# A change to a kernel

A Trainium2 kernel in raw Bass. Each change is traced through the code before it is run; then its result is given, and at the end why.

## The reference

~~~python
import numpy as np
import jax
import jax.numpy as jnp
def _softmax(x, axis=-1):
    return jax.nn.softmax(x, axis=axis)
def _gelu(x):
    return jax.nn.gelu(x, approximate=True)
def _silu(x):
    return jax.nn.silu(x)
def _sigmoid(x):
    return jax.nn.sigmoid(x)
def _layernorm(x, axis=-1, eps=1e-05):
    m = jnp.mean(x, axis=axis, keepdims=True)
    v = jnp.var(x, axis=axis, keepdims=True)
    return (x - m) / jnp.sqrt(v + eps)
def _scatter_add(tgt, idx, src, axis=0):
    return tgt.at[idx].add(src)
def _segment_sum(src, seg, n):
    return jax.ops.segment_sum(src, seg, n)
kernel_name = 'mk_rec_standalone_d1_rec_r8_7edb0b'
def setup_inputs(seed: int=0):
    np.random.seed(seed)
    _w = jnp.asarray
    def _rec_inputs():
        import jax
        import jax.numpy as jnp
        _rk = jax.random.key(seed)
        r_x = -0.000520686 + 1.00062 * jax.random.normal(jax.random.fold_in(_rk, 1), (512, 2, 1024), jnp.float32)
        return r_x
    r_x = _rec_inputs()
    def _L0_rec_setup():
        import jax, jax.numpy as jnp
        import numpy as np
        B, L, D, F = (1024, 2, 1024, 4096)
        key = jax.random.key(seed)
        k1, k2, k3 = jax.random.split(key, 3)
        scale = 1.0 / np.sqrt(D)
        x = jax.random.normal(k1, (B, L, D), dtype=jnp.float32)
        W_enc = jax.random.normal(k2, (L, D, F), dtype=jnp.float32) * scale
        b_enc = jnp.zeros((F,), dtype=jnp.float32)
        W_dec = jax.random.normal(k3, (L, F, D), dtype=jnp.float32) * scale
        b_dec = jnp.zeros((L, D), dtype=jnp.float32)
        return {'x': x, 'W_enc': W_enc, 'b_enc': b_enc, 'W_dec': W_dec, 'b_dec': b_dec}
    _L0_rec_all = _L0_rec_setup()
    _L0_rec_in = {k: v for k, v in _L0_rec_all.items() if k in ('W_enc', 'b_enc', 'W_dec', 'b_dec')}
    del _L0_rec_all
    return {'r_x': r_x, 'L0_rec_W_enc': _L0_rec_in['W_enc'], 'L0_rec_b_enc': _L0_rec_in['b_enc'], 'L0_rec_W_dec': _L0_rec_in['W_dec'], 'L0_rec_b_dec': _L0_rec_in['b_dec']}
def reference(r_x, L0_rec_W_enc, L0_rec_b_enc, L0_rec_W_dec, L0_rec_b_dec):
    import jax
    import jax.numpy as jnp
    def _L0_rec_ref(x, W_enc, b_enc, W_dec, b_dec):
        import jax, jax.numpy as jnp
        import numpy as np
        B, L, D, F = (1024, 2, 1024, 4096)
        f = jax.nn.relu(jnp.einsum('bld,ldf->bf', x, W_enc) + b_enc)
        x_hat = jnp.einsum('bf,lfd->bld', f, W_dec) + b_dec
        return x_hat
    y = _L0_rec_ref(r_x, L0_rec_W_enc, L0_rec_b_enc, L0_rec_W_dec, L0_rec_b_dec)
    return y
_drawn_inputs = setup_inputs
def setup_inputs(seed=0):
    import zlib
    import numpy as np
    out = dict(_drawn_inputs(seed))
    spreads = {'L0_rec_b_enc': (0.0, 0.1), 'L0_rec_b_dec': (0.0, 0.1)}
    factors = {}
    for name, (base, spread) in spreads.items():
        noise = np.random.default_rng([zlib.crc32(name.encode()), seed]).standard_normal(out[name].shape)
        drawn = base * np.exp(spread * noise) if base else spread * noise
        out[name] = jnp.asarray(drawn.astype(out[name].dtype))
    for name, factor in factors.items():
        out[name] = (out[name] * factor).astype(out[name].dtype)
    return out
~~~

## The kernel

This version passes the check below. Lines that stand in the diff are not repeated here, as marked.

~~~python
from contextlib import ExitStack
import concourse.bass as bass
from concourse import mybir
def autoencoder_kernel(nc, xT, w_enc, b_enc, w_dec, b_dec, outT):
    F32 = mybir.dt.float32
    F32R = mybir.dt.float32r
    ACT = mybir.ActivationFunctionType
    ALU = mybir.AluOpType
    P = 128
    K, B = xT.shape
    LAYERS, F, D = w_dec.shape
    HB = B // 2
    C = 512
    PAIRS = 8
    RAW = 4
    WARM = 12
    assert LAYERS == 2 and K == 2 * PAIRS * P and B == 512 and D == 2 * C and F == 8 * C
    RUNS = [("enc1", True, [0, 1, 2, 3], 0), ("enc2", False, [0, 1, 2, 3], 0), ("dec1", False, [0, 1], 0),
            ("dec2", True, [0, 1], 0), ("dec3", True, [1, 0], PAIRS), ("dec4", False, [1, 0], PAIRS)]
# ... lines 20 to 39 stand in the diff
             "dec4": [(False, 2), (False, 3), (False, 4)],
# ... lines 41 to 52 stand in the diff
    TILE_STEP = [1, 2, 3, 4, 5, 5, 6, 6]
# ... lines 54 to 60 stand in the diff
            FORMS_AT.setdefault(form_step(r, i), []).append((r, i))
    w_enc = w_enc.rearrange("l d f -> (l d) f").rearrange("(i p h) f -> i h p f", h=2, p=P)
    x_pairs = xT.rearrange("(i p h) b -> p i h b", h=2, p=P)
    with ExitStack() as ctx:
        def sbuf(name, shape, dt=F32):
            return ctx.enter_context(nc.sbuf_tensor(name, shape, dt))
        def sem(name):
            return ctx.enter_context(nc.semaphore(name))
        place = sbuf("place", [P, 76, HB])
        forms = sbuf("forms", [P, PAIRS, 2, 4, HB], F32R)
        w_raw = sbuf("w_raw", [P, RAW, 4 * C])
        w_split = sbuf("w_split", [P, 2, 2, 2, 2 * C], F32R)
        s_sum = sbuf("s_sum", [P, 2, HB])
        ident = sbuf("ident", [P, P])
        zeros = sbuf("zeros", [P, C], mybir.dt.bfloat16)
        b_enc_sb = sbuf("b_enc_sb", [P, F // P])
# ... lines 77 to 87 stand in the diff
        w_sums_done = sem("w_sums_done")
        hi_done = sem("hi_done")
        lo_done = sem("lo_done")
        form_begun = sem("form_begun")
        form_summed = sem("form_summed")
        form_hi = sem("form_hi")
        form_lo = sem("form_lo")
        multiplied = sem("multiplied")
        copied = sem("copied")
        summed = sem("summed")
        folded = sem("folded")
        transposed = sem("transposed")
        tile_out = sem("tile_out")
        tail_out = [sem("tail_out_act"), sem("tail_out_dve")]
        stored = sem("stored")
        T_PLACE = 72
        X_PLACE = [56, 60, 64, 68, 0, 4, T_PLACE, 48]
        X_AGAIN = 0
        def pair_place(r, i):
            if r < 2:
                return (X_AGAIN if r == 1 and i == PAIRS - 1 else X_PLACE[i]), 2
            q = i + RUNS[r][3]
            return (q // 4) * 16 + (q % 4) * 2, 8
        def whole(block):
            return place[:, block:block + 4, :].rearrange("p (m h) b -> p m (h b)", m=2)
        def out_place(n):
            _, kind, _, c, _ = CHUNKS[n]
            if kind in ("enc1", "enc2"):
                a, b = 8 * (1 + 2 * c), 8 * (2 + 2 * c)
                return a, b, a + 4, b + 4
            if c == 0:
                return 64, T_PLACE, 20, 68
# ... lines 120 to 125 stand in the diff
        def split(s, q, part):
            n = 2 if q == 0 or FOUR[s] else 1
            return w_split[:, s % 2, q, part, 0:n * C]
        def banks(p):
            return sums[:, 2 * p:2 * p + 2, :]
        def form_counts(r, i):
            return r * PAIRS + i + 1
        block = ctx.enter_context(nc.Block())
# ... lines 134 to 141 stand in the diff
                else:
                    row = (i // 4) * 8 * P + (i % 4) * P
                    top, low = w_dec[c, row:row + P, :], w_dec[c, row + 4 * P:row + 5 * P, :]
                if s >= RAW:
                    sp.wait_ge(lo_done, 2 * (s - RAW + 1))
                if four:
                    sp.dma_start(w_pos(s, 0, 2), top).then_inc(w_loaded[s % RAW], 16)
                    sp.dma_start(w_pos(s, 2, 2), low).then_inc(w_loaded[s % RAW], 16)
                else:
                    sp.dma_start(w_pos(s, 0), top[:, C:2 * C]).then_inc(w_loaded[s % RAW], 16)
                    sp.dma_start(w_pos(s, 1, 2), low).then_inc(w_loaded[s % RAW], 16)
            def load_x(i, block, loaded):
                sp.dma_start(whole(block), x_pairs[:, i, :, :]).then_inc(loaded, 16)
            def store(e):
                for t in range(8):
                    if e == 1:
                        sp.wait_ge(tile_out, 32 + t + 1)
                    else:
                        sp.wait_ge(tail_out[t % 2], t // 2 + 1)
# ... lines 161 to 183 stand in the diff
                    load_x(PAIRS - 1, X_AGAIN, x_loaded[PAIRS])
            store(1)
            store(0)
            sp.wait_ge(stored, 16 * 16)
        @block.gpsimd
        def _(pool):
            nc.gpsimd.memset(ident[:], 0.0).then_inc(ident_set, 1)
# ... lines 191 to 203 stand in the diff
                y11, y12, y21, y22 = out_place(n)
                pool.wait_ge(copied, COPIED[n + 1])
                fold(y11, U2)
                pool.wait_ge(summed, SUMMED[n + 1])
                fold(U3, V_PLACE)
                fold(y21, V_PLACE)
                pool.wait_ge(folded, FOLDED[n] + 48)
                fold(y12, U3)
                fold(y22, U3)
        @block.scalar
# ... lines 214 to 222 stand in the diff
                n = 2 if q == 0 or FOUR[s] else 1
                nc.scalar.copy(split(s, q, 0), w_pos(s, 2 * q, n)).then_inc(hi_done, 1)
            def form_his(r, i):
                at, kh = pair_place(r, i)
                if r < 2:
                    act.wait_ge(x_loaded[PAIRS if r == 1 and i == PAIRS - 1 else i], 16)
                else:
# ... lines 230 to 235 stand in the diff
                    act.wait_ge(form_summed, form_counts(r, i))
                    nc.scalar.copy(forms[:, i, 0, 1:4:2, :], s_sum[:]).then_inc(form_hi, 1)
                else:
                    nc.scalar.copy(forms[:, i, 0, 1, :], place[:, at + kh, :]).then_inc(form_hi, 1)
                    act.wait_ge(form_summed, form_counts(r, i))
                    nc.scalar.copy(forms[:, i, 0, 0:3:2, :], s_sum[:]).then_inc(form_hi, 1)
            def copy_out(n, k):
                kind = CHUNKS[n][1]
# ... lines 244 to 249 stand in the diff
                    dst, p = [(y22, 0), (y11, 1), (y12, 2)][k]
                    if n == 8:
                        act.wait_ge(transposed, 32)
                    else:
                        act.wait_ge(form_lo, form_counts(3, 3))
                else:
                    dst, p = [(U2, 0), (U3, 1)][k]
# ... lines 257 to 263 stand in the diff
            def tile(t):
                c, j = t // 8, t % 8
                act.wait_ge(transposed, t + 1)
                src = sums[:, 6 + t % 2, :]
                if c < 4:
                    if t == 0:
                        act.wait_ge(bias_loaded, 32)
                        act.wait_ge(form_lo, form_counts(1, PAIRS - 1))
                    at = 16 * c + 2 * j
                    col = c * 8 + j
                    nc.scalar.activation(place[:, at:at + 2, :], src, ACT.Relu,
                                         bias=b_enc_sb[:, col:col + 1]).then_inc(tile_out, 1)
                else:
                    if t == 32:
                        act.wait_ge(form_lo, form_counts(5, PAIRS - 1))
                    at = OUT_PLACE + 16 + 2 * j
# ... lines 280 to 304 stand in the diff
                for r, i in FORMS_AT.get(s, ()):
# ... lines 306 to 312 stand in the diff
                    tile(32 + j)
            for j in range(0, 8, 2):
                act.wait_ge(transposed, 40 + j + 1)
                at = OUT_PLACE + 2 * j
                nc.scalar.activation(place[:, at:at + 2, :], sums[:, TAIL_BANK[j], :], ACT.Identity,
                                     bias=b_dec_sb[:, j:j + 1]).then_inc(tail_out[0], 1)
        @block.vector
        def _(dve):
            def add(out, a, b, op=ALU.add):
# ... lines 322 to 339 stand in the diff
                n = 2 if q == 0 or FOUR[s] else 1
                add(split(s, q, 1), w_pos(s, 2 * q, n), split(s, q, 0).bitcast(F32),
                    ALU.subtract).then_inc(lo_done, 1)
            def form_sums(r, i):
                at, kh = pair_place(r, i)
                if r < 2:
                    dve.wait_ge(x_loaded[PAIRS if r == 1 and i == PAIRS - 1 else i], 16)
                else:
                    dve.wait_ge(tile_out, 16 if r < 4 else 32)
                if r or i:
                    dve.wait_ge(form_lo, form_counts(r, i) - 1)
                if RUNS[r][1]:
                    add(s_sum[:, 0, :], place[:, at + kh + 1, :], place[:, at + 1, :],
                        ALU.subtract).then_inc(form_begun, 1)
                    dve.wait_ge(form_begun, form_counts(r, i))
                    add(s_sum[:, 1, :], s_sum[:, 0, :], place[:, at, :]).then_inc(form_summed, 1)
                else:
                    add(s_sum[:], place[:, at:at + kh + 1:kh, :], place[:, at + 1:at + kh + 2:kh, :],
                        ALU.subtract).then_inc(form_begun, 1)
                    dve.wait_ge(form_begun, form_counts(r, i))
                    add(s_sum[:, 1, :], s_sum[:, 1, :], s_sum[:, 0, :],
                        ALU.subtract).then_inc(form_summed, 1)
            def form_lo_direct(r, i):
                at, kh = pair_place(r, i)
                dve.wait_ge(form_hi, 2 * form_counts(r, i) - 1)
                if RUNS[r][1]:
                    add(forms[:, i, 1, 0:3:2, :], place[:, at:at + kh + 2:kh + 1, :],
                        forms[:, i, 0, 0:3:2, :].bitcast(F32), ALU.subtract)
                else:
                    add(forms[:, i, 1, 1, :], place[:, at + kh, :],
                        forms[:, i, 0, 1, :].bitcast(F32), ALU.subtract)
            def form_lo_sums(r, i):
                dve.wait_ge(form_hi, 2 * form_counts(r, i))
                which = slice(1, 4, 2) if RUNS[r][1] else slice(0, 3, 2)
                dve.wait_ge(form_summed, form_counts(r, i))
                add(forms[:, i, 1, which, :], s_sum[:], forms[:, i, 0, which, :].bitcast(F32),
                    ALU.subtract).then_inc(form_lo, 1)
            def take_out(n, k):
# ... lines 378 to 384 stand in the diff
                    dve.wait_ge(summed, before)
                if kind == "enc1":
                    dve.wait_ge(copied, COPIED[n] + k)
                    if k == 1:
                        dve.wait_ge(multiplied, ready + 4)
                        op = add(y22, banks(3), y11, sub)
                    elif k == 2:
                        dve.wait_ge(summed, before + 1)
                        op = add(y12, y22, y12, sub)
                    else:
                        op = add(y21, y21, y22, sub)
                elif kind in ("enc2", "dec4"):
                    if n < len(CHUNKS) - 1:
# ... lines 398 to 407 stand in the diff
                        op = add(y21, banks(0), y21, sub)
                    elif k == 3:
                        op = add(y11, y11, banks(1))
                    else:
                        op = add(y12, y12, banks(2))
                else:
                    first = kind == "dec2" or n == UNBROKEN + 1
                    if k == 1:
                        dve.wait_ge(copied, COPIED[n])
                        dve.wait_ge(folded, FOLDED[n])
                        dve.wait_ge(multiplied, ready + 3)
                        op = add(y21, y22 if first else y21, banks(2), sub)
                    else:
                        dve.wait_ge(copied, COPIED[n + 1])
                        dve.wait_ge(multiplied, ready + 4)
# ... lines 423 to 452 stand in the diff
                        take_out(n - 1, m)
                if k == 1 and kind in ("dec2", "dec3"):
# ... lines 455 to 461 stand in the diff
                    lo(s, 0)
                if k == 1 and kind in ("dec2", "dec3"):
# ... lines 464 to 470 stand in the diff
                    form_lo_direct(r, i)
                    form_lo_sums(r, i)
                if k == 1 and kind == "enc1":
                    take_out(n - 1, 2)
                    take_out(n - 1, 3)
            def last_tile(j):
                dve.wait_ge(transposed, 40 + j + 1)
                at = OUT_PLACE + 2 * j
                nc.vector.tensor_scalar(place[:, at:at + 2, :], sums[:, TAIL_BANK[j], :],
                                        b_dec_sb[:, j:j + 1], None, ALU.add).then_inc(tail_out[1], 1)
            for m in range(1, 4):
                take_out(len(CHUNKS) - 1, m)
            last_tile(1)
            last_tile(3)
            take_out(len(CHUNKS) - 1, 4)
            last_tile(5)
# ... lines 487 to 509 stand in the diff
                            if copy:
                                pe.wait_ge(copied, COPIED[n - 1] + number)
                            else:
                                pe.wait_ge(summed, SUMMED[n - 1] + number)
# ... lines 514 to 529 stand in the diff
                for b in range(4):
                    at = (top if b < 2 else low) + (b % 2) * 2 + (j % 4) // 2
                    src = place[:, at, (j % 2) * P:(j % 2 + 1) * P]
                    last = nc.tensor.transpose(sums[:, bank, b * P:(b + 1) * P], src, ident[:])
                last.then_inc(transposed, 1)
            pe.wait_ge(zeros_set, 1)
# ... lines 536 to 543 stand in the diff
                    multiply(s + 1, [0])
                if n in TILED:
                    for j in range(8):
                        if TILE_STEP[j] == k:
                            t = TILED.index(n) * 8 + j
                            if t == 0:
                                pe.wait_ge(ident_set, 2)
                            if j == 0:
                                pe.wait_ge(summed, SUMMED[n])
                            if t >= 2:
                                pe.wait_ge(tile_out, t - 1)
                            transpose(n - 1, j, 6 + t % 2)
            n = len(CHUNKS) - 1
            multiply(STEPS - 2, [1])
            multiply(STEPS - 1, [1])
            multiply(STEPS - 2, [2])
            for j in range(8):
                if j == 4:
                    multiply(STEPS - 1, [2])
                pe.wait_ge(summed, SUMMED[n] + (3 if j < 4 else 4))
                if j < 2:
                    pe.wait_ge(tile_out, 38 + j + 1)
                transpose(n, j, TAIL_BANK[j])
def kernel(r_x, L0_rec_W_enc, L0_rec_b_enc, L0_rec_W_dec, L0_rec_b_dec):
    import numpy as np
    import concourse.bacc as bacc
    from concourse.bass_utils import run_bass_kernel_spmd
    x, w_enc, b_enc, w_dec, b_dec = (np.asarray(a) for a in (
        r_x, L0_rec_W_enc, L0_rec_b_enc, L0_rec_W_dec, L0_rec_b_dec))
    batch, layers, width = x.shape
    arrays = {
        "xT": np.ascontiguousarray(x.reshape(batch, layers * width).T),
        "w_enc": np.ascontiguousarray(w_enc),
        "b_enc": np.ascontiguousarray(b_enc.reshape(-1, 128).T),
        "w_dec": np.ascontiguousarray(w_dec),
        "b_dec": np.ascontiguousarray(b_dec.reshape(-1, 128).T),
    }
    nc = bacc.Bacc("TRN2", target_bir_lowering=False, num_devices=1)
    args = [nc.dram_tensor(name, a.shape, mybir.dt.from_np(a.dtype), kind="ExternalInput").ap()
            for name, a in arrays.items()]
    out = nc.dram_tensor("outT", (layers * width, batch), mybir.dt.float32, kind="ExternalOutput").ap()
    autoencoder_kernel(nc, *args, out)
    result = run_bass_kernel_spmd(nc, [arrays], core_ids=[0])
    outT = result.results[0]["outT"]
    return np.ascontiguousarray(outT.T).reshape(batch, layers, width)
~~~

## The check

Each version is built for the chip and then run in the instruction-level simulator with its race detector on. The run must end, and the outputs must be finite and agree with the reference within bounds. A version can fail by a data race, a semaphore race, a deadlock, NaN or inf, wrong values, a read of memory that it has not written, or a refusal by the build. The simulator fills memory that was never written with NaN and refuses most reads of bytes that still belong to an earlier tile.

## Change 1, to the kernel above

~~~diff
--- before.py
+++ after.py
@@ -20,20 +20,32 @@
     CHUNKS = [(r, kind, four, c, base) for r, (kind, four, cs, base) in enumerate(RUNS) for c in cs]
     UNBROKEN = 11
     EMPTIED = [0 if n == UNBROKEN else 1 for n in range(len(CHUNKS))]
-    STEPS = len(CHUNKS) * PAIRS
-    RUN_FIRST = [PAIRS * next(n for n, ch in enumerate(CHUNKS) if ch[0] == r) for r in range(len(RUNS))]
-    RUN_LAST = [PAIRS * max(n for n, ch in enumerate(CHUNKS) if ch[0] == r) for r in range(len(RUNS))]
-    FOUR = [CHUNKS[s // PAIRS][2] for s in range(STEPS)]
+    PLAIN = 2
+    TABLE = []
+    for n, (_, kind, _, c, _) in enumerate(CHUNKS):
+        short = c == 0 and kind in ("enc1", "enc2")
+        if n == 0:
+            TABLE += [(n, k, PAIRS - PLAIN + k, True) for k in range(PLAIN)]
+        TABLE += [(n, k + (PLAIN if n == 0 else 0), k, False) for k in range(PAIRS - PLAIN if short else PAIRS)]
+    STEPS = len(TABLE)
+    FIRST = [next(s for s in range(STEPS) if TABLE[s][0] == n) for n in range(len(CHUNKS))]
+    LAST = [max(s for s in range(STEPS) if TABLE[s][0] == n) for n in range(len(CHUNKS))]
+    RUN_LAST = [FIRST[max(n for n, ch in enumerate(CHUNKS) if ch[0] == r)] for r in range(len(RUNS))]
+    FOUR = [CHUNKS[t[0]][2] for t in TABLE]
+    IS_PLAIN = [t[3] for t in TABLE]
     BLOCKS = []
     for s in range(STEPS):
         before = BLOCKS[-1][1] if s else 0
-        BLOCKS.append((before + 2, before + (4 if FOUR[s] else 3)))
+        if IS_PLAIN[s]:
+            BLOCKS.append((before + 4, before + 8))
+        else:
+            BLOCKS.append((before + 2, before + (4 if FOUR[s] else 3)))
     COPIES = {"enc1": 3, "enc2": 0, "dec1": 3, "dec2": 2, "dec3": 2, "dec4": 0}
     SUMS = {"enc1": 3, "enc2": 4, "dec1": 0, "dec2": 2, "dec3": 2, "dec4": 4}
     FOLDS = {"enc1": 0, "enc2": 0, "dec1": 0, "dec2": 5, "dec3": 5, "dec4": 0}
-    FOLDED = [16 * sum(FOLDS[ch[1]] * e for ch, e in zip(CHUNKS[:n], EMPTIED))
+    FOLDED = [(80 if n else 0) + 16 * sum(FOLDS[ch[1]] * e for ch, e in zip(CHUNKS[:n], EMPTIED))
               for n in range(len(CHUNKS) + 1)]
-    COPIED = [sum(COPIES[ch[1]] * e for ch, e in zip(CHUNKS[:n], EMPTIED)) for n in range(len(CHUNKS) + 1)]
+    COPIED = [4 + sum(COPIES[ch[1]] * e for ch, e in zip(CHUNKS[:n], EMPTIED)) for n in range(len(CHUNKS) + 1)]
     SUMMED = [sum(SUMS[ch[1]] * e for ch, e in zip(CHUNKS[:n], EMPTIED)) for n in range(len(CHUNKS) + 1)]
     FREES = {"enc1": [(True, 1), (True, 2), (True, 3), (False, 1)],
              "enc2": [(False, 2), (False, 3), (False, 4)],
@@ -41,12 +53,8 @@
              "dec1": [(True, 1), (True, 2), (True, 3)],
              "dec2": [(True, 1), (True, 2), (False, 1), (False, 2)],
              "dec3": [(True, 1), (True, 2), (False, 1), (False, 2)]}
-    def by_dma(s):
-        return 4 <= s < PAIRS
     def dve_sums_of(s):
-        if by_dma(s):
-            return 2
-        return 3 if FOUR[s] else 1
+        return 0 if IS_PLAIN[s] else 3 if FOUR[s] else 1
     W_SUMS = [0]
     for s in range(STEPS):
         W_SUMS.append(W_SUMS[-1] + dve_sums_of(s))
@@ -54,7 +62,9 @@
     TILED = [n for n, ch in enumerate(CHUNKS)
              if n and (CHUNKS[n - 1][1] == "enc2" or CHUNKS[n - 1][1] == "dec4")]
     def form_step(r, i):
-        return i - 1 if r == 0 else RUN_LAST[r - 1] + 2 + (11 * i + 3) // 7
+        return [0, 1, 1, 2, 3, 4, 5, 7][i] if r == 0 else RUN_LAST[r - 1] + 2 + (11 * i + 3) // 7
+    FORMS_FRESH = {n for n, ch in enumerate(CHUNKS)
+                   if n == 0 or CHUNKS[n - 1][0] != ch[0] or ch[1] in ("enc1", "enc2") and ch[3] == 1}
     FORMS_AT = {}
     for r in range(len(RUNS)):
         for i in range(PAIRS):
@@ -77,11 +87,10 @@
         b_dec_sb = sbuf("b_dec_sb", [P, LAYERS * D // P])
         sums = ctx.enter_context(nc.psum_tensor("sums", [P, 8, C], F32))
         w_loaded = [sem(f"w_loaded{s}") for s in range(RAW)]
-        w_summed = [sem(f"w_summed{s}") for s in range(RAW)]
         x_loaded = [sem(f"x_loaded{i}") for i in range(PAIRS + 1)]
         piece_loaded = [sem(f"piece_loaded{i}") for i in range(3)]
-        begun_hi = sem("begun_hi")
-        begun_lo = sem("begun_lo")
+        plain_hi = sem("plain_hi")
+        plain_lo = sem("plain_lo")
         bias_loaded = sem("bias_loaded")
         zeros_set = sem("zeros_set")
         ident_set = sem("ident_set")
@@ -120,6 +129,7 @@
             return 0, 8, 12, 4
         V_PLACE, U2, U3 = 16, 24, 28
         OUT_PLACE = 32
+        D_PLACE = [24, 28, 32, 36]
         TAIL_BANK = [6, 7, 0, 1, 2, 3, 4, 5]
         def w_pos(s, p, n=1):
             return w_raw[:, s % RAW, p * C:(p + n) * C]
@@ -134,8 +144,8 @@
         @block.sync
         def _(sp):
             def load_w(s):
-                _, kind, four, c, base = CHUNKS[s // PAIRS]
-                i = s % PAIRS + base
+                _, kind, four, c, base = CHUNKS[TABLE[s][0]]
+                i = TABLE[s][2] + base
                 if kind in ("enc1", "enc2"):
                     cols = slice(c * 2 * C, (c + 1) * 2 * C)
                     top, low = w_enc[i, 0, :, cols], w_enc[i, 1, :, cols]
@@ -161,23 +171,27 @@
                     row = e * D + t * P
                     src = OUT_PLACE + e * 16 + 2 * t
                     sp.dma_start(outT[row:row + P, :], place[:, src:src + 2, :]).then_inc(stored, 16)
-            first_x = whole(X_PLACE[0])
-            sp.dma_start(first_x[:, 0, :], x_pairs[:, 0, 0, :]).then_inc(piece_loaded[0], 16)
-            sp.dma_start(w_pos(0, 0), w_enc[0, 0, :, 0:C]).then_inc(piece_loaded[1], 16)
-            sp.dma_start(first_x[:, 1, :], x_pairs[:, 0, 1, :]).then_inc(x_loaded[0], 16)
-            sp.dma_start(w_pos(0, 1), w_enc[0, 0, :, C:2 * C]).then_inc(piece_loaded[2], 16)
-            sp.dma_start(w_pos(0, 3), w_enc[0, 1, :, C:2 * C]).then_inc(w_loaded[0], 16)
-            sp.dma_start(w_pos(0, 2), w_enc[0, 1, :, 0:C]).then_inc(w_loaded[0], 16)
-            for s in range(1, RAW):
-                load_x(s, X_PLACE[s], x_loaded[s])
-                load_w(s)
+            i = TABLE[0][2]
+            first_x = whole(X_PLACE[i])
+            sp.dma_start(first_x[:, 0, :], x_pairs[:, i, 0, :]).then_inc(piece_loaded[0], 16)
+            sp.dma_start(w_pos(0, 0), w_enc[i, 0, :, 0:C]).then_inc(piece_loaded[1], 16)
+            sp.dma_start(w_pos(0, 1), w_enc[i, 0, :, C:2 * C]).then_inc(piece_loaded[2], 16)
+            sp.dma_start(first_x[:, 1, :], x_pairs[:, i, 1, :]).then_inc(x_loaded[i], 16)
+            sp.dma_start(w_pos(0, 2, 2), w_enc[i, 1, :, 0:2 * C]).then_inc(w_loaded[0], 32)
+            load_x(TABLE[1][2], X_PLACE[TABLE[1][2]], x_loaded[TABLE[1][2]])
+            load_w(1)
+            load_x(0, X_PLACE[0], x_loaded[0])
+            load_x(1, X_PLACE[1], x_loaded[1])
+            load_w(2)
+            load_x(2, X_PLACE[2], x_loaded[2])
+            load_w(3)
             sp.dma_start(b_enc_sb[:], b_enc).then_inc(bias_loaded, 16)
             sp.dma_start(b_dec_sb[:], b_dec).then_inc(bias_loaded, 16)
-            for s in range(RAW, PAIRS):
-                load_x(s, X_PLACE[s], x_loaded[s])
-                load_w(s)
+            for i in range(3, PAIRS - PLAIN):
+                load_x(i, X_PLACE[i], x_loaded[i])
+                load_w(i + 1)
             again = form_step(1, 4) + RAW
-            for s in range(PAIRS, STEPS):
+            for s in range(PAIRS - PLAIN + 1, STEPS):
                 load_w(s)
                 if s == again:
                     sp.wait_ge(form_lo, form_counts(1, 4))
@@ -191,13 +205,18 @@
             pool.wait_ge(ident_set, 1)
             nc.gpsimd.affine_select(out=ident[:], in_=ident[:], compare_op=ALU.not_equal, fill=1.0,
                                     base=0, pattern=[[-1, P]], channel_multiplier=1).then_inc(ident_set, 1)
-            for s in range(PAIRS):
-                if by_dma(s):
-                    pool.wait_ge(w_loaded[s % RAW], 32 * (s // RAW + 1))
-                    pool.dma_start(w_pos(s, 1), w_pos(s, 0),
-                                   accum_op=ALU.add).then_inc(w_summed[s % RAW], 16)
             def fold(dst, src):
                 pool.dma_start(whole(dst), whole(src), accum_op=ALU.add).then_inc(folded, 16)
+            y11, y12, y21, y22 = out_place(0)
+            d11, d12, d21, d22 = D_PLACE
+            pool.wait_ge(copied, 4)
+            pool.wait_ge(summed, SUMMED[1])
+            pool.dma_start(whole(y22), whole(y12)).then_inc(folded, 16)
+            fold(y11, d11)
+            fold(y21, d21)
+            pool.wait_ge(folded, 48)
+            fold(y22, d22)
+            fold(y12, d12)
             for n, (_, kind, _, _, _) in enumerate(CHUNKS):
                 if not FOLDS[kind] or not EMPTIED[n]:
                     continue
@@ -214,9 +233,7 @@
         def _(act):
             def hi(s, q):
                 act.wait_ge(w_loaded[s % RAW], 32 * (s // RAW + 1))
-                if by_dma(s):
-                    act.wait_ge(w_summed[s % RAW], 16)
-                if q or not by_dma(s):
+                if not IS_PLAIN[s]:
                     act.wait_ge(w_sums_done, W_SUMS[s + 1])
                 if s >= 2:
                     act.wait_ge(multiplied, BLOCKS[s - 2][q])
@@ -230,6 +247,8 @@
                     act.wait_ge(tile_out, 16 if r < 4 else 32)
                 if r > 0:
                     act.wait_ge(multiplied, BLOCKS[RUN_LAST[r - 1] + i][1])
+                elif i >= PAIRS - PLAIN:
+                    act.wait_ge(multiplied, BLOCKS[i - PAIRS + PLAIN][1])
                 if RUNS[r][1]:
                     nc.scalar.copy(forms[:, i, 0, 0:3:2, :],
                                    place[:, at:at + kh + 2:kh + 1, :]).then_inc(form_hi, 1)
@@ -244,6 +263,8 @@
                 y11, y12, y21, y22 = out_place(n)
                 if kind == "enc1":
                     dst, p = [(y11, 0), (y12, 1), (y21, 2)][k]
+                    if n == 1:
+                        act.wait_ge(folded, 80)
                     if n >= 2:
                         act.wait_ge(form_lo, form_counts(0, 7) if n == 2 else form_counts(1, 3))
                 elif kind == "dec1":
@@ -257,7 +278,7 @@
                     act.wait_ge(form_lo, form_counts(3, PAIRS - 1))
                     act.wait_ge(summed, SUMMED[n])
                     act.wait_ge(folded, FOLDED[n])
-                act.wait_ge(multiplied, BLOCKS[n * PAIRS + PAIRS - 1][0] - 2 + p + 1)
+                act.wait_ge(multiplied, BLOCKS[LAST[n]][0] - 2 + p + 1)
                 negative = kind != "enc1" and dst in (y22, U3)
                 nc.scalar.activation(whole(dst), banks(p), ACT.Copy,
                                      scale=-1.0 if negative else 1.0).then_inc(copied, 1)
@@ -280,25 +301,39 @@
                     col = D // P + j
                     nc.scalar.activation(place[:, at:at + 2, :], src, ACT.Identity,
                                          bias=b_dec_sb[:, col:col + 1]).then_inc(tile_out, 1)
-            at, kh = pair_place(0, 0)
+            def plain_copy(k):
+                act.wait_ge(multiplied, BLOCKS[PLAIN - 1][0] + k + 1)
+                nc.scalar.copy(whole(D_PLACE[k]), banks(k)).then_inc(copied, 1)
+            i = TABLE[0][2]
+            at, _ = pair_place(0, i)
             act.wait_ge(piece_loaded[0], 16)
-            nc.scalar.copy(forms[:, 0, 0, 0, :], place[:, at, :]).then_inc(begun_hi, 1)
+            nc.scalar.copy(forms[:, i, 0, 0:2, :], place[:, at:at + 2, :]).then_inc(plain_hi, 1)
             act.wait_ge(piece_loaded[1], 16)
-            nc.scalar.copy(split(0, 0, 0)[:, 0:C], w_pos(0, 0)).then_inc(begun_hi, 1)
-            act.wait_ge(x_loaded[0], 16)
-            nc.scalar.copy(forms[:, 0, 0, 2, :], place[:, at + kh + 1, :]).then_inc(form_hi, 1)
-            act.wait_ge(form_summed, 1)
-            nc.scalar.copy(forms[:, 0, 0, 1:4:2, :], s_sum[:]).then_inc(form_hi, 1)
-            act.wait_ge(w_sums_done, 1)
+            nc.scalar.copy(split(0, 0, 0)[:, 0:C], w_pos(0, 0)).then_inc(plain_hi, 1)
+            act.wait_ge(piece_loaded[2], 16)
             nc.scalar.copy(split(0, 0, 0)[:, C:2 * C], w_pos(0, 1)).then_inc(hi_done, 1)
+            act.wait_ge(x_loaded[i], 16)
+            nc.scalar.copy(forms[:, i, 0, 2:4, :], place[:, at + 2:at + 4, :]).then_inc(plain_hi, 1)
             for s in range(STEPS):
-                n, k = s // PAIRS, s % PAIRS
+                n, k = TABLE[s][0:2]
+                if s == PLAIN:
+                    plain_copy(0)
                 if s:
                     hi(s, 0)
+                if s == PLAIN:
+                    plain_copy(1)
+                    plain_copy(2)
                 emptied = n > 0 and EMPTIED[n - 1]
                 if emptied and k == 1 and COPIES[CHUNKS[n - 1][1]] > 2:
                     copy_out(n - 1, 2)
                 hi(s, 1)
+                if s == 0:
+                    i = TABLE[1][2]
+                    at, _ = pair_place(0, i)
+                    act.wait_ge(x_loaded[i], 16)
+                    nc.scalar.copy(forms[:, i, 0, :, :], place[:, at:at + 4, :]).then_inc(plain_hi, 1)
+                if s == PLAIN:
+                    plain_copy(3)
                 if emptied and k == 0 and COPIES[CHUNKS[n - 1][1]] > 1:
                     copy_out(n - 1, 0)
                     copy_out(n - 1, 1)
@@ -306,7 +341,7 @@
                     form_his(r, i)
                 for m in TILED:
                     for j in range(8):
-                        if s == m * PAIRS + TILE_STEP[j] + 2:
+                        if s == FIRST[m] + TILE_STEP[j] + 2:
                             tile(TILED.index(m) * 8 + j)
             for j in range(8):
                 if TILE_STEP[j] + 2 >= PAIRS:
@@ -322,18 +357,16 @@
                 return nc.vector.tensor_tensor(out, a, b, op)
             def w_sums(s):
                 first = W_SUMS[s]
+                if IS_PLAIN[s]:
+                    return
                 dve.wait_ge(w_loaded[s % RAW], 32 * (s // RAW + 1))
-                if by_dma(s):
-                    dve.wait_ge(w_summed[s % RAW], 16)
-                else:
-                    dst, src = (1, 0) if FOUR[s] else (0, 2)
-                    add(w_pos(s, dst), w_pos(s, dst), w_pos(s, src)).then_inc(w_sums_done, 1)
-                    if not FOUR[s]:
-                        return
-                    first += 1
-                    dve.wait_ge(w_sums_done, first)
+                dst, src = (1, 0) if FOUR[s] else (0, 2)
+                add(w_pos(s, dst), w_pos(s, dst), w_pos(s, src)).then_inc(w_sums_done, 1)
+                if not FOUR[s]:
+                    return
+                dve.wait_ge(w_sums_done, first + 1)
                 add(w_pos(s, 3), w_pos(s, 3), w_pos(s, 1)).then_inc(w_sums_done, 1)
-                dve.wait_ge(w_sums_done, first + 1)
+                dve.wait_ge(w_sums_done, first + 2)
                 add(w_pos(s, 2), w_pos(s, 2), w_pos(s, 3)).then_inc(w_sums_done, 1)
             def lo(s, q):
                 dve.wait_ge(hi_done, 2 * s + q + 1)
@@ -378,7 +411,7 @@
                 kind = CHUNKS[n][1]
                 y11, y12, y21, y22 = (whole(at) for at in out_place(n))
                 u2, v = whole(U2), whole(V_PLACE)
-                ready = BLOCKS[n * PAIRS + PAIRS - 1][0] - 2
+                ready = BLOCKS[LAST[n]][0] - 2
                 before = SUMMED[n]
                 sub = ALU.subtract
                 if k == 1 and before:
@@ -398,10 +431,11 @@
                         dve.wait_ge(multiplied, ready + (1 if k <= 2 else k - 1))
                     else:
                         dve.wait_ge(multiplied, BLOCKS[STEPS - 3][1] + 2 * (1 if k <= 2 else k - 1))
-                    if kind == "dec4":
-                        dve.wait_ge(folded, FOLDED[n])
+                    first_chunk = kind == "enc2" and CHUNKS[n][3] == 0
+                    if kind == "dec4" or first_chunk:
+                        dve.wait_ge(folded, 80 if first_chunk else FOLDED[n])
                     if k == 1:
-                        op = add(y22, y12 if kind == "enc2" else y22, banks(0), sub)
+                        op = add(y22, y12 if kind == "enc2" and not first_chunk else y22, banks(0), sub)
                     elif k == 2 and kind == "enc2":
                         op = add(y21, y21, banks(0))
                     elif k == 2:
@@ -423,30 +457,28 @@
                         op = add(v, banks(3), u2, sub)
                 op.then_inc(summed, 1)
             nc.vector.memset(zeros[:], 0.0).then_inc(zeros_set, 1)
-            at, kh = pair_place(0, 0)
-            dve.wait_ge(begun_hi, 1)
-            add(forms[:, 0, 1, 0, :], place[:, at, :], forms[:, 0, 0, 0, :].bitcast(F32),
-                ALU.subtract).then_inc(begun_lo, 1)
-            dve.wait_ge(begun_hi, 2)
+            i = TABLE[0][2]
+            at, _ = pair_place(0, i)
+            dve.wait_ge(plain_hi, 1)
+            add(forms[:, i, 1, 0:2, :], place[:, at:at + 2, :], forms[:, i, 0, 0:2, :].bitcast(F32),
+                ALU.subtract).then_inc(plain_lo, 1)
+            dve.wait_ge(plain_hi, 2)
             add(split(0, 0, 1)[:, 0:C], w_pos(0, 0), split(0, 0, 0)[:, 0:C].bitcast(F32),
-                ALU.subtract).then_inc(begun_lo, 1)
-            form_sums(0, 0)
-            dve.wait_ge(piece_loaded[2], 16)
-            add(w_pos(0, 1), w_pos(0, 1), w_pos(0, 0)).then_inc(w_sums_done, 1)
-            dve.wait_ge(form_hi, 1)
-            add(forms[:, 0, 1, 2, :], place[:, at + kh + 1, :], forms[:, 0, 0, 2, :].bitcast(F32),
-                ALU.subtract)
-            form_lo_sums(0, 0)
+                ALU.subtract).then_inc(plain_lo, 1)
             dve.wait_ge(hi_done, 1)
             add(split(0, 0, 1)[:, C:2 * C], w_pos(0, 1), split(0, 0, 0)[:, C:2 * C].bitcast(F32),
                 ALU.subtract).then_inc(lo_done, 1)
-            dve.wait_ge(w_loaded[0], 32)
-            dve.wait_ge(w_sums_done, 1)
-            add(w_pos(0, 3), w_pos(0, 3), w_pos(0, 1)).then_inc(w_sums_done, 1)
-            dve.wait_ge(w_sums_done, 2)
-            add(w_pos(0, 2), w_pos(0, 2), w_pos(0, 3)).then_inc(w_sums_done, 1)
+            dve.wait_ge(plain_hi, 3)
+            add(forms[:, i, 1, 2:4, :], place[:, at + 2:at + 4, :], forms[:, i, 0, 2:4, :].bitcast(F32),
+                ALU.subtract).then_inc(plain_lo, 1)
+            lo(0, 1)
+            i = TABLE[1][2]
+            at, _ = pair_place(0, i)
+            dve.wait_ge(plain_hi, 4)
+            add(forms[:, i, 1, :, :], place[:, at:at + 4, :], forms[:, i, 0, :, :].bitcast(F32),
+                ALU.subtract).then_inc(plain_lo, 1)
             for s in range(STEPS):
-                n, k = s // PAIRS, s % PAIRS
+                n, k = TABLE[s][0:2]
                 kind = CHUNKS[n - 1][1] if n and EMPTIED[n - 1] else None
                 if k == 1 and kind in ("enc2", "dec4"):
                     for m in range(1, 5):
@@ -455,7 +487,7 @@
                     take_out(n - 1, 1)
                 for r, i in FORMS_AT.get(s, ()):
                     form_sums(r, i)
-                late = s < PAIRS or k == 1 and kind in ("dec2", "dec3")
+                late = s < PLAIN + 2 or k == 1 and kind in ("dec2", "dec3")
                 if s + 1 < STEPS and not late:
                     w_sums(s + 1)
                 if s:
@@ -464,7 +496,8 @@
                     take_out(n - 1, 2)
                 if k == 1 and kind == "enc1":
                     take_out(n - 1, 1)
-                lo(s, 1)
+                if s:
+                    lo(s, 1)
                 if late:
                     w_sums(s + 1)
                 for r, i in FORMS_AT.get(s, ()):
@@ -487,23 +520,43 @@
             last_tile(7)
         @block.tensor
         def _(pe):
+            def split_product(out, form, cols, slot, w_hi, w_lo, start, stop):
+                for m in range(2):
+                    v_hi = forms[:, slot, 0, form, m * P:(m + 1) * P]
+                    v_lo = forms[:, slot, 1, form, m * P:(m + 1) * P]
+                    nc.tensor.matmul(out[:, m, :], v_hi, w_hi[:, cols], start=start, stop=False)
+                    nc.tensor.matmul(out[:, m, :], v_lo, w_hi[:, cols], start=False, stop=False)
+                    last = nc.tensor.matmul(out[:, m, :], v_hi, w_lo[:, cols], start=False, stop=stop)
+                last.then_inc(multiplied, 1)
+            def multiply_plain(s):
+                slot = TABLE[s][2]
+                for q in range(2):
+                    for d in ((0, 2, 1, 3) if q == 0 else (0, 1, 2, 3)):
+                        if s == 0 and q == 0 and d == 0:
+                            pe.wait_ge(plain_lo, 2)
+                        elif s == 0 and q == 0 and d == 1:
+                            pe.wait_ge(lo_done, 1)
+                        elif d == 0:
+                            pe.wait_ge(hi_done, 2 * s + q + 1)
+                            pe.wait_ge(lo_done, 2 * s + q + 1)
+                            pe.wait_ge(plain_lo, 3 if s == 0 else 4)
+                        cols = slice((d % 2) * C, (d % 2 + 1) * C)
+                        split_product(banks(d), 2 * q + d // 2, cols, slot, split(s, q, 0), split(s, q, 1),
+                                      s == 0 and q == 0, s == PLAIN - 1 and q == 1)
             def multiply(s, products):
-                n, k = s // PAIRS, s % PAIRS
-                r, kind, four, c, _ = CHUNKS[n]
-                if n * PAIRS == RUN_FIRST[r] and s > 0:
-                    pe.wait_ge(form_lo, form_counts(r, k))
+                n, k, slot, _ = TABLE[s]
+                r, kind = CHUNKS[n][0:2]
+                if n in FORMS_FRESH:
+                    pe.wait_ge(form_lo, form_counts(r, slot))
                 for p in products:
                     q = p // 2
-                    if s == 0 and p == 0:
-                        pe.wait_ge(begun_lo, 2)
-                    elif s == 0 and p == 1:
-                        pe.wait_ge(form_lo, 1)
-                        pe.wait_ge(lo_done, 1)
-                    elif p % 2 == 0:
+                    if p % 2 == 0:
                         pe.wait_ge(hi_done, 2 * s + q + 1)
                         pe.wait_ge(lo_done, 2 * s + q + 1)
-                    begins = k == 0 and n != UNBROKEN + 1
-                    if begins and n > 0:
+                    begins = (s == FIRST[n] or s == PLAIN) and n != UNBROKEN + 1
+                    if s == PLAIN:
+                        pe.wait_ge(copied, p + 1)
+                    elif begins and n > 0:
                         old = FREES[CHUNKS[n - 1][1]]
                         if p < len(old):
                             copy, number = old[p]
@@ -514,16 +567,8 @@
                         elif kind == "dec2":
                             pe.wait_ge(tile_out, 32)
                     cols = slice((p % 2) * C, (p % 2 + 1) * C)
-                    w_hi, w_lo = split(s, q, 0)[:, cols], split(s, q, 1)[:, cols]
-                    for m in range(2):
-                        out = sums[:, 2 * p + m, :]
-                        v_hi = forms[:, k, 0, p, m * P:(m + 1) * P]
-                        v_lo = forms[:, k, 1, p, m * P:(m + 1) * P]
-                        nc.tensor.matmul(out, v_hi, w_hi, start=k == 0 and n != UNBROKEN + 1, stop=False)
-                        nc.tensor.matmul(out, v_lo, w_hi, start=False, stop=False)
-                        last = nc.tensor.matmul(out, v_hi, w_lo, start=False,
-                                                stop=k == PAIRS - 1 and n != UNBROKEN)
-                    last.then_inc(multiplied, 1)
+                    split_product(banks(p), p, cols, slot, split(s, q, 0), split(s, q, 1),
+                                  begins, s == LAST[n] and n != UNBROKEN)
             def transpose(n, j, bank):
                 y11, y12, y21, y22 = out_place(n)
                 top, low = (y11, y21) if j < 4 else (y12, y22)
@@ -536,8 +581,10 @@
             for _ in range(WARM):
                 nc.tensor.matmul(sums[:, 7, :], zeros[:, 0:P], zeros[:], start=True, stop=True)
             for s in range(STEPS):
-                n, k = s // PAIRS, s % PAIRS
-                if s < STEPS - 2:
+                n, k = TABLE[s][0:2]
+                if IS_PLAIN[s]:
+                    multiply_plain(s)
+                elif s < STEPS - 2:
                     multiply(s, range(4 if FOUR[s] else 3))
                 elif s == STEPS - 2:
                     multiply(s, [0])
~~~

### Trace

1. The hunks, in order.
   - Tables: `TABLE`, `FIRST`, `LAST`, `IS_PLAIN`. `BLOCKS` gives 4 and 4 to plain steps. `FOLDED` is offset by 80 and `COPIED` by 4. `by_dma` goes. `form_step` for run 0 becomes a list, and `FORMS_FRESH` is new.
   - Semaphores: `w_summed`, `begun_hi` and `begun_lo` go; `plain_hi` and `plain_lo` come. `D_PLACE` names blocks 24 to 39.
   - sync: new prologue order, one load with an increment of 32, pairs 6 and 7 first.
   - gpsimd: the weight-sum DMAs go; one copy and four folds for chunk 0 come.
   - scalar: `hi` waits, slot waits for forms 6 and 7, a `folded` wait, `plain_copy`, new prologue.
   - vector: `w_sums`, enc2 first-chunk operands, new prologue, `late`.
   - tensor: `split_product`, `multiply_plain`, form waits, start and stop flags.

2. Tables by hand. Chunk 0 holds (0,0,6,plain), (0,1,7,plain), then k = 2..7 with slots 0..5. Chunks 1 to 3 have 8 steps each, so `FIRST[3]` = 24. Chunk 4 is short: steps 32 to 37. `FIRST[5]` = 38 and STEPS = 126. `BLOCKS[0]` = (4,8), `BLOCKS[1]` = (12,16), `BLOCKS[2]` = (18,20). Pairs 6 and 7 are complete from the plain products, so enc1 and enc2 for c = 0 both skip them consistently.

3. Does the single load with `then_inc(w_loaded[0], 32)` count correctly? The Trainium skill's page on DMA says that an increment above 16 gets its excess from the sequencer, and that only the full count means landed. Readers wait for 32, the full count. `load_w(4)` waits for `lo_done` 2, after both step-0 halves are read. This closes.

4. Do the prologue operands line up? ACT copies forms 0:2 of slot 6 (`plain_hi` 1), the first weight half (2), the second half (`hi_done` 1), then forms 2:4 (`plain_hi` 3). DVE follows with `plain_lo` 1 and 2, `lo_done` 1, `plain_lo` 3. PE takes d = 0,2 after `plain_lo` 2 and d = 1,3 after `lo_done` 1. DVE's `lo(0, 1)` waits for `hi_done` 2, which ACT gives at `hi(0, 1)` in its s = 0 trip; that trip skips `hi(s, 0)`, so nothing blocks it. ACT then copies slot 7, giving `plain_hi` 4, and DVE adds `plain_lo` 4. The prologue completes.

5. Are the banks drained correctly? In step 1, q = 0 gives `multiplied` 9..12, and q = 1 in order d = 0..3 gives 13..16. `plain_copy(k)` waits for 13+k, and PE at s = 2 waits for `copied` p+1. Each bank pair is finished before its copy and copied before it is restarted.

6. Could `D_PLACE` be overwritten too soon? Chunk 1 writes y11 = 24, y12 = 32, y21 = 28, y22 = 36, the same blocks. ACT waits for `folded` 80 before its first copy, and DVE's y22 write waits for that copy. Pool has copied y12 to y22 and waited for 48 before adding to either. `FOLDED` for later chunks begins at 80. No gap appears here.

7. Now the form schedule, which the diff changes to `[0, 1, 1, 2, 3, 4, 5, 7][i]`. `FORMS_AT[0]` = [(0,0)], `FORMS_AT[1]` = [(0,1), (0,2)], `FORMS_AT[2]` = [(0,3)]. Can DVE take two forms in one step? Its trip first runs `for r, i in FORMS_AT.get(s, ()): form_sums(r, i)`, and only after `lo(s, 1)` and the late `w_sums` comes the second loop with `form_lo_direct` and `form_lo_sums`.

8. At s = 0, `form_sums(0, 0)` skips its `form_lo` wait, since `if r or i` is false. ACT's `form_his(0, 0)` gives `form_hi` 1 and 2, and `form_lo_sums(0, 0)` raises `form_lo` to 1.

9. At s = 1, `form_sums(0, 1)` executes `dve.wait_ge(form_lo, form_counts(r, i) - 1)`: form_counts(0,1) = 2, so it waits for 1 and passes. It raises `form_summed` to 2. Next `form_sums(0, 2)`: form_counts(0,2) = 3, so DVE waits for `form_lo` 2.

10. Who supplies `form_lo` 2? The only increment is in `form_lo_sums`, on DVE. The second would come from `form_lo_sums(0, 1)`, in the later loop of this same s = 1 trip. DVE's stream is in order, so it waits on an instruction behind itself. The new prologue issues no `form_lo` increment: the old explicit `form_lo_sums(0, 0)` was removed, and its replacement is the s = 0 loop of step 8. No spare count exists.

11. Did the earlier schedule ever double up? Run 0 used i - 1, with form 0 built in the prologue, and later runs use (11i+3)//7 = 0,2,3,5,6,8,9,11. All steps were distinct, so this wait never met two forms in one trip. The wait also guards the single `s_sum` buffer, whose contents for form 1 are still needed by DVE's `form_lo_sums`.

12. Consequences: DVE never reaches `lo(1, 0)`, so `lo_done` stays at 2. PE at s = 1 waits for `lo_done` 3. ACT passes `form_his(0, 1)` and then stops for `form_summed` 3 in `form_his(0, 2)`. sync stops at `load_w(5)`, which needs `lo_done` 4. Pool waits for `copied` 4. Nobody can release DVE.

13. Remaining places, briefly. Reuse of form slots 6 and 7 waits for `multiplied` 8 and 16, which end the two plain steps. For enc2 c = 0, y22 already holds y12 plus the plain part, and the new operand choice uses it. The reload of x7 waits for `form_lo` 13 before touching block 0. None gives an earlier fault.

14. Weighing: the DVE self-wait at s = 1 is fixed by program order and counts, holds on every schedule, and comes before any output. The accesses issued before it are ordered by steps 3 and 4. The forecast is a deadlock, found by the build or by the simulator.

Verdict before the run: it deadlocks (chance of passing: 3 in 100).

### Result

The version deadlocked.

~~~text
DeadlockException: Deadlock detected!
simulate(): machine quiescent with 15 timeline(s) still parked — deadlock:
  Core 0: DVE waits for an instruction of its own.
  Core 0: DVE is stuck at I-1967 (TensorTensor, kernel.py:357): form_lo (Sem127) is 1 and must be >= 2. DVE I-1984 (TensorTensor, kernel.py:357) would add 1, but comes 9 instructions after this wait, on the same engine; 46 more instructions would add to it.
~~~

## Trying a fix

Steps 9 and 10 found this: DVE's wait for `form_lo` 2, held at 1, is `form_sums(0, 2)`; the missing increment, I-1984, is `form_lo_sums(0, 1)`, 9 instructions later. Repair needs one form per step. Moving form 2 displaces forms 3 to 6; the wait must keep protecting `s_sum`.

~~~diff
--- before.py
+++ after.py
@@ -63,5 +63,5 @@
              if n and (CHUNKS[n - 1][1] == "enc2" or CHUNKS[n - 1][1] == "dec4")]
     def form_step(r, i):
-        return [0, 1, 1, 2, 3, 4, 5, 7][i] if r == 0 else RUN_LAST[r - 1] + 2 + (11 * i + 3) // 7
+        return i if r == 0 else RUN_LAST[r - 1] + 2 + (11 * i + 3) // 7
     FORMS_FRESH = {n for n, ch in enumerate(CHUNKS)
                    if n == 0 or CHUNKS[n - 1][0] != ch[0] or ch[1] in ("enc1", "enc2") and ch[3] == 1}
~~~

Each trip now finishes form i before form i + 1 needs `s_sum`. PE needs slot i of chunk 0 at step i + 2, while form i is built at step i; forms 6 and 7 come at steps 6 and 7, after the plain steps and well before chunk 1 reads them at steps 14 and 15. No count or space changes. The remaining risk is a fault in the plain products, drains or folds, which the stop at step 1 would have hidden. Chance of passing: 87 in 100.

The patched version passed the check.

The run confirms that the wait on `form_lo` was the only fault the check finds; the patched version was not run on a chip. The patch cures it and keeps the plain products, but gives up building forms 2 to 6 one step earlier. "Repair needs one form per step" is too strong: two can share one if `form_sums(0, 2)` is issued after `form_lo_sums(0, 1)`, in the later `FORMS_AT` loop.

## Why change 1 failed

The deciding rule is that an instruction cannot be released by a later one on its own queue. It comes from the message and from the Trainium skill's page on TensorE, which calls VectorE strict FIFO. By it a chip would hang too (not run). Before the change, `i - 1` and `(11 * i + 3) // 7` protected these lines by giving each form its own step within a run.

The trace in hindsight. The forecast was right, and by the real cause; steps 9 and 10 decided it.

The message settles that the prologue leaves no spare `form_lo` increment. Steps 5, 6 and 13, on the bank drain, the `D_PLACE` reuse and the slot reuse, concern parts that the stopped run did not complete. The patched version leaves those lines as they are, apart from the step at which forms 2 to 6 are built, and passes the simulator, which settles nothing about the chip.

To carry over. When a schedule table lets two items fall in one loop trip, run that trip by hand on each in-order engine: where an item's first phase waits for the previous item's last phase and both run on the same engine, that last phase must be issued before the phase that waits for it.
